# A change to a kernel

A Trainium2 kernel in raw Bass. Each change is traced through the code before it is run; then its result is given, and at the end why.

## The inputs

From the reference program:

~~~python
kernel_name = 'mk_hybrid_d1_jaxref_r8_99d317'
~~~

The reference program's inputs, by name, type and shape:

~~~text
L0_attn_a_x: float32 [16, 512, 128]
L0_attn_a_qkv_w: float32 [128, 384]
L0_attn_a_qkv_b: float32 [384]
L0_attn_a_out_w: float32 [128, 128]
L0_attn_a_out_b: float32 [128]
L0_attn_b_W_in: float32 [512, 128]
L0_attn_b_W_x: float32 [40, 256]
L0_attn_b_W_dt: float32 [256, 8]
L0_attn_b_b_dt: float32 [256]
L0_attn_b_A_log: float32 [256, 16]
L0_attn_b_W_bc: float32 [32, 256]
L0_attn_b_W_zy: float32 [256, 256]
L0_attn_b_W_mix: float32 [256, 256]
L0_attn_b_D: float32 [256]
L0_attn_b_ln_gamma: float32 [256]
L0_attn_b_ln_beta: float32 [256]
L0_attn_b_W_out: float32 [128, 256]
L0_ffn_router_w: float32 [8, 128]
L0_ffn_gate_w: float32 [8, 128, 256]
L0_ffn_gate_b: float32 [8, 256]
L0_ffn_up_w: float32 [8, 128, 256]
L0_ffn_up_b: float32 [8, 256]
L0_ffn_down_w: float32 [8, 256, 128]
L0_ffn_down_b: float32 [8, 128]
~~~

## The kernel

This version passes the check below. Parts that the changes do not touch are left out, as marked.

~~~python
from contextlib import ExitStack
import numpy as np
import concourse.bass as bass
from concourse import mybir
P = 128
F32 = mybir.dt.float32
U32 = mybir.dt.uint32
ALU = mybir.AluOpType
ACT = mybir.ActivationFunctionType
AX = mybir.AxisListType.X
B, T, DM = 16, 512, 128
TB = T // P
NH, HD = 16, 8
HG = 4
SCALE = HD ** -0.5
NE, DF = 8, 256
FB = DF // P
DI, NS, DR = 256, 16, 8
DB = DI // P
GC = 8
NG = DI // GC
NR = 32 // GC
ITERS, STEP, EPS = 8, 0.99, 1e-5
TH = T // 2
HB = TH // P
RING = (0, 1, 2, 4)
NHID, NPROD = 8, 8
LAG = 2
ORDER = [16 * h + NR * q + r for h in range(DB) for r in range(NR) for q in range(4)]
class Place:
    def __init__(self, seq, section, turn=0):
        self.seq, self.section, self.turn = seq, section, turn
class Signal:
    def __init__(self, sem, before, turn, behind, unit=1):
        self.sem, self.n, self.unit = sem, (before, turn, behind), unit
        self.seen = [0, 0, 0]
        self.total = before + ITERS * turn + behind
    def up(self, at):
        self.seen[at.section] += 1
        return self.unit
    def count(self, at, k):
        before, turn, _ = self.n
        skipped = (0, before, before + ITERS * turn)[at.section]
        value = at.seq * (self.total * self.unit) + (skipped + k) * self.unit
        return value + at.turn * (turn * self.unit) if at.section == 1 else value
    def last(self, at):
        return self.count(at, self.seen[at.section])
def hybrid_kernel(nc, t, out):
    with ExitStack() as ctx:
        sems = []
        def sb(name, shape, dt=F32):
            return ctx.enter_context(nc.sbuf_tensor(name, shape, dt))
        def signal(name, before=0, turn=0, behind=0, unit=1):
            s = Signal(ctx.enter_context(nc.semaphore(name)), before, turn, behind, unit)
            sems.append((name, s))
            return s
        ps = ctx.enter_context(nc.psum_tensor("ps", [P, 8, 512], F32))
        WEIGHTS = {
# ... lines 59 to 70 left out
        ident = w["ident"]
        eps = sb("eps", [P, 1])
        held = sb("held", [P, 32])
        gamma_s = sb("gamma_s", [P, DB])
        beta_s = sb("beta_s", [P, DB])
        decay = sb("decay", [P, NG])
        mix_y = sb("mix_y", [P, DB, DI])
        hend = sb("hend", [P, NG])
        mix_xd = sb("mix_xd", [P, DB, DI])
        mix_yd = sb("mix_yd", [P, DB, DI])
        x_in = sb("x_in", [P, TB, DM])
        x_res = sb("x_res", [P, TB, DM])
        x_out = sb("x_out", [P, TB, DM])
        xn = sb("xn", [P, TB, DM])
        xnT = sb("xnT", [P, T])
        stats = sb("stats", [P, TB, 6])
        meanvar = sb("meanvar", [P, TB, 2])
        std = sb("std", [P, TB])
        rstd = sb("rstd", [P, TB])
        nmr = sb("nmr", [P, TB])
# ... lines 91 to 93 left out
        def piece(n):
            at, used[0] = used[0], used[0] + n
            assert used[0] <= NG * T
            return region[:, at:at + n]
        work = sb("work", [P, (NHID + NPROD) * TH])
# ... lines 99 to 103 left out
        scr = third[:, 6144:10240]
        def ring(at, n):
            return work[:, at * T:(at + n) * T].rearrange("p (k t) -> p k t", t=T)
        kmask = piece(NH * T).rearrange("p (h t) -> p h t", h=NH)
# ... lines 108 to 114 left out
        QT = scr[:, 3584:4096]
        KT = work[:, 4 * T:5 * T]
# ... lines 117 to 122 left out
        rt = sb("rt", [P, 8, TB, NE])
        top = sb("top", [P, TB, 8])
        topi = sb("topi", [P, TB, 8], U32)
        topf = sb("topf", [P, TB, 8])
        rs = sb("rs", [P, 4, TB])
        cT = sb("cT", [NE, T])
        gs = ring(0, 2)
        hid = ring(2, 4).rearrange("p (e f) t -> p e f t", f=FB)
        acc = sb("acc", [P, TB, DM])
        xT = sb("xT", [P, DB, T])
        yT = sb("yT", [P, DB, T + 1])
        dtlow = sb("dtlow", [DR + 1, T])
        delta = sb("delta", [P, TB, DI])
        sp = [scr[:, 1024 * k:1024 * (k + 1)] for k in range(4)]
        bcs = sb("bcs", [P, HB, 2, NS])
        bcq = sb("bcq", [P, HB, 2, NS])
        b_norm = sb("b_norm", [P, HB, NS])
        c_norm = sb("c_norm", [P, HB, NS, GC])
# ... lines 141 to 152 left out
        loaded = ctx.enter_context(nc.semaphore("loaded"))
        prepared = ctx.enter_context(nc.semaphore("prepared"))
        prep_a = ctx.enter_context(nc.semaphore("prep_a"))
        prepared_v = ctx.enter_context(nc.semaphore("prepared_v"))
# ... lines 157 to 161 left out
        vchain = signal("vchain", 109, 16, 20)
        class Norm:
            def __init__(self, name, *n):
                self.var = signal(name + "_var", *n)
                self.std = signal(name + "_std", *n)
                self.xn = signal(name + "_xn", *n)
                self.turned = signal(name + "_turned", *n)
                self.xnT = signal(name + "_xnT", *n)
# ... lines 170 to 205 left out
        summed = signal("summed", NE, 0, NE)
        xT_done = signal("xT_done", 1)
        xT_copied = signal("xT_copied", 1)
        dt_done = signal("dt_done", 1)
        dt_copied = signal("dt_copied", 1)
        dl_done = signal("dl_done", 1)
        dl_copied = signal("dl_copied", 1)
        dl_neg = signal("dl_neg", 1)
        dl_exp = signal("dl_exp", 1)
        dl_w = signal("dl_w", 1)
        dl_ln = signal("dl_ln", 1)
        dl_ready = signal("dl_ready", 1)
        expanded = signal("expanded", 1)
# ... lines 219 to 252 left out
        bank = lambda n: ps[:, n, :]
        blocks = lambda n: ps[:, n, :].rearrange("p (b c) -> p b c", b=TB)
        wide = ps[:, 5:7, :].rearrange("p k c -> p (k c)").rearrange("p (b c) -> p b c", b=TB)
        du_groups = lambda tb: du[:, tb, :].rearrange("p (g c) -> p g c", c=GC)
        half5 = ps[:, 5, :].rearrange("p (b c) -> p b c", b=HB)
        half6 = ps[:, 6, :].rearrange("p (b c) -> p b c", b=HB)
# ... lines 259 to 261 left out
        def _(eng):
# ... lines 263 to 265 left out
            for name in WEIGHTS:
                eng.dma_start(w[name][:], t[name]).then_inc(loaded, 16)
            eng.dma_start(w_dt[0:DR, :], t["w_dt"]).then_inc(loaded, 16)
            eng.dma_start(w_dt[DR:DR + 1, :], t["b_dt"]).then_inc(loaded, 16)
            eng.dma_start(down_b[:], t["down_b"]).then_inc(stored.sem, 16)
            def load_experts():
                for dst, name in ((gate_w, "gate_w"), (up_w, "up_w"), (down_w, "down_w")):
                    eng.dma_start(dst, t[name]).then_inc(experts_loaded.sem, 16)
# ... lines 274 to 291 left out
        def _(eng):
            def turn_norm(at, n, dst):
                eng.wait_ge(n.xn.sem, n.xn.count(at, 1))
                for tb in range(TB):
                    mm = eng.transpose(dst[:, tb, :], xn[:, tb, :], ident[:])
                mm.then_inc(n.turned.sem, n.turned.up(at))
# ... lines 298 to 310 left out
                def score(u):
                    h, qb = divmod(u, TB)
                    if qb == 0:
                        eng.wait_ge(kmasked.sem, kmasked.count(at, h + 1))
                    if u == 0:
                        eng.wait_ge(qt_copied.sem, qt_copied.count(at, 1))
                    if u >= 3:
                        eng.wait_ge(exped.sem, exped.count(at, u - 2))
                    mm = eng.matmul(bank(u % 3), QT[:, qb * P:(qb + 1) * P], kmask[:, h, :],
                                    start=True, stop=True)
                    mm.then_inc(scored.sem, scored.up(at))
                def turn(u):
                    h, qb = divmod(u, TB)
                    eng.wait_ge(exped.sem, exped.count(at, u + 1))
                    if qb == 0 and h > 0:
                        eng.wait_ge(p_copied_v.sem, p_copied_v.count(at, h))
                        eng.wait_ge(p_copied_a.sem, p_copied_a.count(at, h))
                    for kb in range(TB):
                        mm = eng.transpose(ps[:, 3 + kb, qb * P:(qb + 1) * P],
                                           probs[:, u % 4, kb * P:(kb + 1) * P], ident[:])
                    if qb == TB - 1:
                        mm.then_inc(p_turned.sem, p_turned.up(at))
# ... lines 333 to 345 left out
                def turn_out(c):
                    eng.wait_ge(o_copied.sem, o_copied.count(at, c + 1))
                    for tb in range(TB):
                        mm = eng.transpose(blocks(7)[:, tb, :], oT[:, tb * P:(tb + 1) * P], ident[:])
                    mm.then_inc(o_turned.sem, o_turned.up(at))
# ... lines 351 to 377 left out
                def into(u):
                    e, f = divmod(u, FB)
                    if u >= 2:
                        eng.wait_ge(silued.sem, silued.count(at, u - 1))
                    mm = eng.matmul(bank(u % 2), gate_w[:, e, f * P:(f + 1) * P], xnT[:],
                                    start=True, stop=True)
                    mm.then_inc(gated.sem, gated.up(at))
                    if u >= 2:
                        eng.wait_ge(hidden.sem, hidden.count(at, u - 1))
                    mm = eng.matmul(bank(2 + u % 2), up_w[:, e, f * P:(f + 1) * P], xnT[:],
                                    start=True, stop=True)
                    mm.then_inc(upped.sem, upped.up(at))
                def down(e):
                    eng.wait_ge(hidden.sem, hidden.count(at, FB * (e + 1)))
                    if e >= 2:
                        eng.wait_ge(summed.sem, summed.count(at, e - 1))
                    for tb in range(TB):
                        for f in range(FB):
                            mm = eng.matmul(blocks(6 + e % 2)[:, tb, :],
                                            hid[:, e % 2, f, tb * P:(tb + 1) * P],
                                            down_w[:, e, f, :], start=(tb == 0 and f == 0),
                                            stop=(tb == TB - 1 and f == FB - 1))
                    mm.then_inc(downed.sem, downed.up(at))
# ... lines 401 to 418 left out
            def ssm_inputs(at):
# ... lines 420 to 429 left out
                mm.then_inc(dt_done.sem, dt_done.up(at))
                eng.wait_ge(dt_copied.sem, dt_copied.count(at, 1))
                for tb in range(TB):
                    mm = eng.matmul(wide[:, tb, :], dtlow[:, tb * P:(tb + 1) * P], w_dt[:],
                                    start=(tb % 2 == 0), stop=(tb % 2 == 1))
                mm.then_inc(dl_done.sem, dl_done.up(at))
                eng.wait_ge(dl_ready.sem, dl_ready.count(at, 1))
                eng.wait_ge(expanded.sem, expanded.count(at, 1))
                for g in range(NG):
                    if g >= 4:
                        eng.wait_ge(da_ready.sem, da_ready.count(at, g - 3))
                    for tb in range(TB):
                        mm = eng.transpose(blocks(RING[g % 4])[:, tb, :], group(tb // HB, tb % HB, g),
                                           ident[:])
                    mm.then_inc(dl_rep.sem, dl_rep.up(at))
            def group(hf, tb, g):
                return scan_in[:, hf, tb, g].rearrange("p n c -> p (n c)")
            def tokens(hf, tb, shift=1):
                at = (hf * HB + tb) * P + shift
                return slice(at, at + P)
            def front_x(at, hf, kf):
                for tb in range(HB):
                    for h in range(DB):
                        eng.matmul(ps[:, 7, tb * 32:(tb + 1) * 32], xT[:, h, tokens(hf, tb, 0)],
                                   w["w_x"][:, h, DR:DR + 2 * NS], start=(tb == 0 and h == 0),
                                   stop=False)
                for tb in range(HB):
                    for h in range(DB):
                        eng.matmul(half6[:, tb, :], xT[:, h, tokens(hf, tb, 0)], w["w_mix"][:, h, :],
                                   start=(tb == 0 and h == 0), stop=False)
            def front_y(at, hf, kf):
                eng.wait_ge(y_ready.sem, y_ready.count(at, kf + 1 if at.section else 1))
                for tb in range(HB):
                    for h in range(DB):
                        mm = eng.matmul(ps[:, 7, tb * 32:(tb + 1) * 32], yT[:, h, tokens(hf, tb, 0)],
                                        w["w_bc"][:, h, :], start=False,
                                        stop=(tb == HB - 1 and h == DB - 1))
                mm.then_inc(bc_done.sem, bc_done.up(at))
                for tb in range(HB):
                    for h in range(DB):
                        mm = eng.matmul(half6[:, tb, :], yT[:, h, tokens(hf, tb)], mix_y[:, h, :],
                                        start=False, stop=(tb == HB - 1 and h == DB - 1))
                mm.then_inc(u_done.sem, u_done.up(at))
            def front_c(at, hf, kf):
                eng.wait_ge(c_ready.sem, c_ready.count(at, kf + 1))
                for tb in range(HB):
                    mm = eng.transpose(ps[:, 7, TH + tb * P:TH + (tb + 1) * P],
                                       c_norm[:, tb].rearrange("p n c -> p (n c)"), ident[:])
                mm.then_inc(c_rep.sem, c_rep.up(at))
            def back_d(at, hf):
                for tb in range(HB):
                    for h in range(DB):
                        eng.matmul(half5[:, tb, :], xT[:, h, tokens(hf, tb, 0)], mix_xd[:, h, :],
                                   start=(tb == 0 and h == 0), stop=False)
                    for h in range(DB):
                        eng.matmul(half5[:, tb, :], yT[:, h, tokens(hf, tb)], mix_yd[:, h, :],
                                   start=False, stop=False)
            def back_z(at, hf, kb):
                eng.wait_ge(ysc_copied.sem, ysc_copied.count(at, kb + 1))
                for tb in range(HB):
                    for h in range(DB):
                        mm = eng.matmul(half5[:, tb, h * P:(h + 1) * P],
                                        yscT[:, h, tb * P:(tb + 1) * P], ident[:], start=False,
                                        stop=(tb == HB - 1 and h == DB - 1))
                mm.then_inc(z_done.sem, z_done.up(at))
            def back_v(at, hf, kb):
                eng.wait_ge(v_done.sem, v_done.count(at, kb + 1))
                for h in range(DB):
                    for tb in range(HB):
                        mm = eng.transpose(ps[:, 5, h * TH + tb * P:h * TH + (tb + 1) * P],
                                           vn[:, tb, h * P:(h + 1) * P], ident[:])
                mm.then_inc(vt_done.sem, vt_done.up(at))
            def sum_states(at, ks, k):
                eng.wait_ge(prod_done.sem, prod_done.count(at, NG // 2 * ks + 2 * k + 2))
                for s in range(4 * k, 4 * k + 4):
                    g = ORDER[s]
                    q, r, h = (g // NR) % 4, g % NR, g // 16
                    mm = eng.matmul(ps[32 * q:32 * q + 32, 3, h * TH:(h + 1) * TH],
                                    w["sel"][:, r, :], prod[:, s % NPROD, :],
                                    start=(r == 0), stop=(r == NR - 1))
                mm.then_inc(nsummed.sem, nsummed.up(at))
            def scan_unit(at, hf, ks, filled, kb, kf):
                other = 1 - hf
                follows = kb is not None
                for p in range(NG // 2):
# ... lines 515 to 525 left out
                    if follows and p < LAG:
                        sum_states(at, ks - 1, NG // 4 - LAG + p)
                    if p == 5 and follows:
                        eng.wait_ge(ysc_copied.sem, ysc_copied.count(at, ks + 1))
                    if p >= 5 and p % 2 == 1:
                        sum_states(at, ks, (p - 5) // 2)
                    if p == 2 and kf is not None:
                        front_x(at, other, kf)
                    if p == 3 and follows:
                        back_z(at, other, kb)
                    if p == 6 and follows:
                        back_v(at, other, kb)
                    if p == (8 if follows else 3) and kf is not None:
                        front_y(at, other, kf)
                    if p == (11 if follows else 6) and kf is not None:
                        front_c(at, other, kf)
                    if p == 14:
                        if kf is None:
                            eng.wait_ge(y_ready.sem, y_ready.count(at, 1))
                        back_d(at, hf)
                if kf is None:
                    for k in range(NG // 4 - LAG, NG // 4):
                        sum_states(at, ks, k)
            def ssm_output(at):
                eng.wait_ge(y_ready.sem, y_ready.count(at, 2))
                for e in range(DB):
                    eng.matmul(bank(e), w["w_in"][:, DI + e * P:DI + (e + 1) * P], xnT[:],
                               start=True, stop=False)
                    for h in range(DB):
                        mm = eng.matmul(bank(e), w["w_zy"][:, h, e * P:(e + 1) * P], yT[:, h, 0:T],
                                        start=False, stop=(h == DB - 1))
                mm.then_inc(z2_done.sem, z2_done.up(at))
                eng.wait_ge(gy_done.sem, gy_done.count(at, 1))
                for tb in range(TB):
                    for h in range(DB):
                        mm = eng.matmul(blocks(2)[:, tb, :], gy[:, h, tb * P:(tb + 1) * P],
                                        w["w_out"][:, h, :], start=(tb == 0 and h == 0),
                                        stop=(tb == TB - 1 and h == DB - 1))
                mm.then_inc(o2_done.sem, o2_done.up(at))
# ... lines 565 to 587 left out
        def _(eng):
            def root(at, n):
                eng.wait_ge(n.var.sem, n.var.count(at, 1))
                eng.activation(std[:], meanvar[:, :, 1], ACT.Sqrt, bias=eps[:]).then_inc(n.std.sem, n.std.up(at))
                eng.wait_ge(n.turned.sem, n.turned.count(at, 1))
                eng.activation(xnT[:], bank(4), ACT.Copy).then_inc(n.xnT.sem, n.xnT.up(at))
            def attention(at):
                root(at, n_att)
                eng.wait_ge(qk_turned.sem, qk_turned.count(at, 1))
                eng.activation(KT, bank(6), ACT.Copy).then_inc(kt_copied.sem, kt_copied.up(at))
                eng.activation(QT, bank(5), ACT.Copy).then_inc(qt_copied.sem, qt_copied.up(at))
                def exp(u):
                    eng.wait_ge(maxed.sem, maxed.count(at, u + 1))
                    if u >= 4 and u % TB == 0:
                        eng.wait_ge(p_turned.sem, p_turned.count(at, u // TB))
                    eng.activation(probs[:, u % 4, :], bank(u % 3), ACT.Exp,
                                                bias=nbias[:, u % 8:u % 8 + 1], scale=SCALE).then_inc(exped.sem, exped.up(at))
                def copy(h):
                    eng.wait_ge(p_turned.sem, p_turned.count(at, h + 1))
                    if h >= HG and h % HG == 0:
                        eng.wait_ge(pv_done.sem, pv_done.count(at, h // HG))
                    for kb in (2, 3):
                        ins = eng.activation(probsT[:, h % HG, kb, :], bank(3 + kb), ACT.Copy)
                    ins.then_inc(p_copied_a.sem, p_copied_a.up(at))
                def copy_out(c):
                    eng.wait_ge(pv_done.sem, pv_done.count(at, c + 1))
                    eng.activation(oT, bank(7), ACT.Copy).then_inc(o_copied.sem, o_copied.up(at))
                units = NH * TB
                for u in range(units + 8):
# ... lines 617 to 622 left out
                eng.wait_ge(a_turned.sem, a_turned.count(at, 1))
                eng.activation(attnT, bank(7), ACT.Copy).then_inc(a_copied.sem, a_copied.up(at))
            def mixture(at):
                root(at, n_moe)
                eng.wait_ge(r_shift.sem, r_shift.count(at, 1))
                eng.activation(rt[:, 1], rt[:, 0], ACT.Exp).then_inc(r_exp.sem, r_exp.up(at))
                def silu(u):
                    e, f = divmod(u, FB)
                    eng.wait_ge(gated.sem, gated.count(at, u + 1))
                    if u >= 2:
                        eng.wait_ge(hidden.sem, hidden.count(at, u - 1))
                    eng.activation(gs[:, u % 2, :], bank(u % 2), ACT.Silu,
                                                 bias=w["gate_b"][:, e, f:f + 1]).then_inc(silued.sem, silued.up(at))
                for u in range(4):
                    silu(u)
                eng.wait_ge(c_turned.sem, c_turned.count(at, 1))
                eng.activation(cT[:], ps[0:NE, 5, :], ACT.Copy).then_inc(comb_copied.sem, comb_copied.up(at))
                for u in range(4, NE * FB):
                    silu(u)
            def ssm_inputs(at):
                root(at, n_ssm)
                eng.wait_ge(xT_done.sem, xT_done.count(at, 1))
                eng.activation(
                    xT[:].rearrange("p h t -> p (h t)"),
                    ps[:, 5:7, :].rearrange("p h t -> p (h t)"), ACT.Copy).then_inc(xT_copied.sem, xT_copied.up(at))
                eng.wait_ge(dt_done.sem, dt_done.count(at, 1))
                eng.activation(dtlow[0:DR, :], ps[0:DR, 4, :], ACT.Copy).then_inc(dt_copied.sem, dt_copied.up(at))
                eng.wait_ge(dl_done.sem, dl_done.count(at, 1))
                eng.activation(
                    sp[0], ps[:, 5:7, :].rearrange("p h t -> p (h t)"), ACT.Copy).then_inc(dl_copied.sem, dl_copied.up(at))
                eng.wait_ge(dl_neg.sem, dl_neg.count(at, 1))
                eng.activation(sp[1], sp[1], ACT.Exp).then_inc(dl_exp.sem, dl_exp.up(at))
                eng.wait_ge(dl_w.sem, dl_w.count(at, 1))
                eng.activation(sp[3], sp[2], ACT.Ln).then_inc(dl_ln.sem, dl_ln.up(at))
                for g in range(NG):
                    eng.wait_ge(dl_rep.sem, dl_rep.count(at, g + 1))
                    eng.activation(da[:, g, :], bank(RING[g % 4]), ACT.Exp,
                                                   scale=decay[:, g:g + 1]).then_inc(da_ready.sem, da_ready.up(at))
            def front(at, hf, kf):
                eng.wait_ge(ss_done.sem, ss_done.count(at, kf + 1))
                eng.activation(nrm[:], ss[:], ACT.Sqrt).then_inc(nrm_done.sem, nrm_done.up(at))
                eng.wait_ge(c_rep.sem, c_rep.count(at, kf + 1))
                eng.activation(crep[:, hf, :], ps[:, 7, TH:T], ACT.Copy).then_inc(c_copied.sem, c_copied.up(at))
                eng.wait_ge(du_done.sem, du_done.count(at, kf + 1))
                eng.wait_ge(b_ready.sem, b_ready.count(at, kf + 1))
                for n in range(NS):
                    ins = eng.activation(scan_in[:, hf, 0, :, n, :], du_groups(0), ACT.Copy,
                                         scale=b_norm[:, 0, n:n + 1])
                ins.then_inc(filled_a.sem, filled_a.up(at))
            def back(at, hf, kb, last):
# ... lines 673 to 679 left out
                eng.activation(yscT[:].rearrange("p h t -> p (h t)"), bank(3),
                                                 ACT.Copy).then_inc(ysc_copied.sem, ysc_copied.up(at))
                eng.wait_ge(zvar.sem, zvar.count(at, kb + 1))
                eng.activation(std[:, 0:HB], meanvar[:, 0:HB, 1], ACT.Sqrt, bias=eps[:]).then_inc(zstd.sem, zstd.up(at))
# ... lines 684 to 694 left out
            def ssm_output(at):
                eng.wait_ge(z2_done.sem, z2_done.count(at, 1))
                eng.activation(gz.rearrange("p h t -> p (h t)"),
                                              ps[:, 0:2, :].rearrange("p h t -> p (h t)"), ACT.Silu).then_inc(z2_silu.sem, z2_silu.up(at))
            eng.wait_ge(loaded, 16 * n_loads)
            eng.activation(decay[:], w["a_log"][:], ACT.Exp).then_inc(prep_a, 1)
# ... lines 701 to 719 left out
        def _(eng):
            def hold(eng):
                holds.append(len(holds))
                eng.memset(held[:, holds[-1]:holds[-1] + 1], 0.0)
            holds = []
            def moments(at, src, done, nb=TB):
                for tb in range(nb):
                    ins = eng.bn_stats(stats[:, tb, :], src[:, tb, :])
                ins.then_inc(vchain.sem, vchain.up(at))
                eng.wait_ge(vchain.sem, vchain.last(at))
                hold(eng)
                for tb in range(nb):
                    ins = eng.bn_aggr(meanvar[:, tb, :], stats[:, tb, :])
                ins.then_inc(done.sem, done.up(at))
            def norm(at, n, src):
                moments(at, src, n.var)
                eng.wait_ge(n.std.sem, n.std.count(at, 1))
                eng.reciprocal(rstd[:], std[:]).then_inc(vchain.sem, vchain.up(at))
                eng.wait_ge(vchain.sem, vchain.last(at))
                for tb in range(TB):
                    ins = eng.tensor_scalar(xn[:, tb, :], src[:, tb, :], meanvar[:, tb, 0:1],
                                            rstd[:, tb:tb + 1], ALU.subtract, ALU.mult)
                ins.then_inc(n.xn.sem, n.xn.up(at))
# ... lines 743 to 776 left out
                def rowmax(u):
                    eng.wait_ge(scored.sem, scored.count(at, u + 1))
                    eng.tensor_reduce(smax[:, u % 8:u % 8 + 1], bank(u % 3), AX, ALU.max).then_inc(vchain.sem, vchain.up(at))
                    eng.wait_ge(vchain.sem, vchain.last(at))
                    eng.tensor_scalar(nbias[:, u % 8:u % 8 + 1], smax[:, u % 8:u % 8 + 1],
                                                   -SCALE, None, ALU.mult).then_inc(maxed.sem, maxed.up(at))
                def copy(h):
                    eng.wait_ge(p_turned.sem, p_turned.count(at, h + 1))
                    if h >= HG and h % HG == 0:
                        eng.wait_ge(pv_done.sem, pv_done.count(at, h // HG))
                    for kb in (0, 1):
                        ins = eng.tensor_copy(probsT[:, h % HG, kb, :], bank(3 + kb))
                    ins.then_inc(p_copied_v.sem, p_copied_v.up(at))
                def normalise(c):
                    eng.wait_ge(o_turned.sem, o_turned.count(at, c + 1))
                    o = blocks(7).rearrange("p b (j r) -> p b j r", r=32)
                    eng.reciprocal(rsum[:], o[:, :, :, HD]).then_inc(vchain.sem, vchain.up(at))
                    eng.wait_ge(vchain.sem, vchain.last(at))
                    dst = attn[:, :, c * HG * HD:(c + 1) * HG * HD].rearrange("p b (j r) -> p b j r", r=HD)
                    eng.tensor_tensor(
                        dst, o[:, :, :, 0:HD],
                        rsum[:].rearrange("p b (j o) -> p b j o", o=1).broadcast_to([P, TB, HG, HD]),
                        ALU.mult).then_inc(o_normed.sem, o_normed.up(at))
# ... lines 800 to 809 left out
            def mixture(at, dst, ready):
# ... lines 811 to 821 left out
                eng.wait_ge(vchain.sem, vchain.last(at))
                eng.tensor_tensor(rt[:, 2], rt[:, 1], per_token(rs[:, 2]), ALU.mult).then_inc(vchain.sem, vchain.up(at))
                eng.wait_ge(vchain.sem, vchain.last(at))
                hold(eng)
# ... lines 826 to 838 left out
                eng.tensor_tensor(
                    rt[:, 4], numbers, topf[:, :, 1:2].broadcast_to([P, TB, NE]), ALU.is_equal).then_inc(vchain.sem, vchain.up(at))
                eng.wait_ge(vchain.sem, vchain.last(at))
                eng.tensor_tensor(rt[:, 5], rt[:, 3], rt[:, 4], ALU.add).then_inc(vchain.sem, vchain.up(at))
                eng.wait_ge(vchain.sem, vchain.last(at))
                eng.tensor_tensor(rt[:, 6], rt[:, 5], rt[:, 2], ALU.mult).then_inc(vchain.sem, vchain.up(at))
                eng.wait_ge(vchain.sem, vchain.last(at))
                eng.tensor_reduce(rs[:, 3], rt[:, 6], AX, ALU.add).then_inc(vchain.sem, vchain.up(at))
                eng.wait_ge(vchain.sem, vchain.last(at))
                eng.tensor_scalar(rs[:, 1], rs[:, 3], 1e-9, None, ALU.add).then_inc(vchain.sem, vchain.up(at))
                eng.wait_ge(vchain.sem, vchain.last(at))
                eng.reciprocal(rs[:, 2], rs[:, 1]).then_inc(vchain.sem, vchain.up(at))
                eng.wait_ge(vchain.sem, vchain.last(at))
                eng.tensor_tensor(rt[:, 7], rt[:, 6], per_token(rs[:, 2]), ALU.mult).then_inc(r_comb.sem, r_comb.up(at))
                def hide(u):
                    e, f = divmod(u, FB)
                    eng.wait_ge(upped.sem, upped.count(at, u + 1))
                    eng.wait_ge(silued.sem, silued.count(at, u + 1))
                    if e >= 2 and f == 0:
                        eng.wait_ge(downed.sem, downed.count(at, e - 1))
                    eng.scalar_tensor_tensor(
                        out=hid[:, e % 2, f, :], in0=bank(2 + u % 2), scalar=w["up_b"][:, e, f:f + 1],
                        in1=gs[:, u % 2, :], op0=ALU.add, op1=ALU.mult).then_inc(hidden.sem, hidden.up(at))
                def add_expert(e):
                    eng.wait_ge(downed.sem, downed.count(at, e + 1))
                    to = dst if e == NE - 1 else acc
                    for tb in range(TB):
                        ins = eng.scalar_tensor_tensor(
                            out=to[:, tb, :], in0=blocks(6 + e % 2)[:, tb, :],
                            scalar=rt[:, 7, tb, e:e + 1], in1=acc[:, tb, :], op0=ALU.mult, op1=ALU.add)
                    ins.then_inc(summed.sem, summed.up(at))
                    if e == NE - 1:
                        return ins
                    eng.wait_ge(summed.sem, summed.count(at, e + 1))
                for u in range(4):
                    hide(u)
                eng.wait_ge(biased.sem, biased.count(at, 1))
                eng.tensor_tensor(acc[:], blocks(4), x_res[:], ALU.add).then_inc(vchain.sem, vchain.up(at))
                eng.wait_ge(vchain.sem, vchain.last(at))
                for e in range(NE):
                    if e == NE - 1 and ready is not None:
                        eng.wait_ge(stored.sem, stored.count(at, 1))
                    add_expert(e)
                    if e < NE - 2:
# ... lines 883 to 887 left out
            def ssm_inputs(at):
                norm(at, n_ssm, x_res)
                eng.wait_ge(dl_copied.sem, dl_copied.count(at, 1))
                eng.scalar_tensor_tensor(out=sp[1], in0=sp[0], scalar=-1.0, in1=sp[0],
                                                       op0=ALU.mult, op1=ALU.min).then_inc(dl_neg.sem, dl_neg.up(at))
                eng.wait_ge(dl_exp.sem, dl_exp.count(at, 1))
                eng.tensor_scalar(sp[2], sp[1], 1.0, None, ALU.add).then_inc(dl_w.sem, dl_w.up(at))
                eng.wait_ge(dl_w.sem, dl_w.count(at, 1))
                eng.scalar_tensor_tensor(out=sp[1], in0=sp[2], scalar=-1.0, in1=sp[1],
                                                          op0=ALU.add, op1=ALU.subtract).then_inc(vchain.sem, vchain.up(at))
                eng.wait_ge(vchain.sem, vchain.last(at))
                eng.wait_ge(dl_ln.sem, dl_ln.count(at, 1))
                eng.reciprocal(sp[2], sp[2]).then_inc(vchain.sem, vchain.up(at))
                eng.wait_ge(vchain.sem, vchain.last(at))
                eng.tensor_tensor(sp[1], sp[1], sp[2], ALU.mult).then_inc(vchain.sem, vchain.up(at))
                eng.wait_ge(vchain.sem, vchain.last(at))
                eng.tensor_tensor(sp[3], sp[3], sp[1], ALU.subtract).then_inc(vchain.sem, vchain.up(at))
                eng.wait_ge(vchain.sem, vchain.last(at))
                eng.scalar_tensor_tensor(
                    out=delta[:].rearrange("p b c -> p (b c)"), in0=sp[0], scalar=0.0, in1=sp[3],
                    op0=ALU.max, op1=ALU.add).then_inc(dl_ready.sem, dl_ready.up(at))
                eng.wait_ge(dl_ready.sem, dl_ready.count(at, 1))
                eng.memset(yT[:], 0.0).then_inc(y_ready.sem, y_ready.up(at))
                for tb in range(TB):
                    ins = eng.tensor_copy(
                        scan_in[:, tb // HB, tb % HB],
                        delta[:, tb, :].rearrange("p (g o c) -> p g o c", o=1, c=GC).broadcast_to([P, NG, NS, GC]))
                ins.then_inc(expanded.sem, expanded.up(at))
            def front_bc(at, hf, kf):
                eng.wait_ge(bc_done.sem, bc_done.count(at, kf + 1))
                eng.tensor_copy(bcs[:].rearrange("p b k n -> p (b k n)"),
                                                 ps[:, 7, 0:HB * 2 * NS]).then_inc(vchain.sem, vchain.up(at))
                eng.wait_ge(vchain.sem, vchain.last(at))
                eng.tensor_tensor(bcq[:], bcs[:], bcs[:], ALU.mult).then_inc(vchain.sem, vchain.up(at))
                eng.wait_ge(vchain.sem, vchain.last(at))
                eng.tensor_reduce(ss[:], bcq[:].rearrange("p b k n -> p (b k) n"),
                                                 AX, ALU.add).then_inc(ss_done.sem, ss_done.up(at))
            def front_norm(at, hf, kf):
                eng.wait_ge(nrm_done.sem, nrm_done.count(at, kf + 1))
                eng.tensor_scalar(rn[:], nrm[:], EPS, None, ALU.max).then_inc(vchain.sem, vchain.up(at))
                eng.wait_ge(vchain.sem, vchain.last(at))
                eng.reciprocal(rn[:], rn[:]).then_inc(vchain.sem, vchain.up(at))
                eng.wait_ge(vchain.sem, vchain.last(at))
                r = rn[:].rearrange("p (b k) -> p k b", k=2)
                eng.tensor_tensor(
                    c_norm[:], bcs[:, :, 1, :].rearrange("p b (n o) -> p b n o", o=1).broadcast_to([P, HB, NS, GC]),
                    r[:, 1].rearrange("p (b o q) -> p b o q", o=1, q=1).broadcast_to([P, HB, NS, GC]),
                    ALU.mult).then_inc(c_ready.sem, c_ready.up(at))
                eng.tensor_tensor(
                    b_norm[:], bcs[:, :, 0, :],
                    r[:, 0].rearrange("p (b o) -> p b o", o=1).broadcast_to([P, HB, NS]), ALU.mult).then_inc(b_ready.sem, b_ready.up(at))
            def front_du(at, hf, kf):
                eng.wait_ge(u_done.sem, u_done.count(at, kf + 1))
                eng.tensor_tensor(du[:], half6, delta[:, hf * HB:(hf + 1) * HB, :],
                                                 ALU.mult).then_inc(du_done.sem, du_done.up(at))
            def fill(at, hf, kf, ns):
                if ns[0] == 0:
                    eng.wait_ge(du_done.sem, du_done.count(at, kf + 1))
                    eng.wait_ge(b_ready.sem, b_ready.count(at, kf + 1))
                for n in ns:
                    ins = eng.tensor_scalar(scan_in[:, hf, 1, :, n, :], du_groups(1),
                                            b_norm[:, 1, n:n + 1], None, ALU.mult)
                if ns[-1] == NS - 1:
                    ins.then_inc(filled_v.sem, filled_v.up(at))
            def back_var(at, hf, kb):
                eng.wait_ge(z_done.sem, z_done.count(at, kb + 1))
                moments(at, half5, zvar, HB)
            def back_norm(at, hf, kb):
                eng.wait_ge(zstd.sem, zstd.count(at, kb + 1))
                eng.reciprocal(rstd[:, 0:HB], std[:, 0:HB]).then_inc(vchain.sem, vchain.up(at))
                eng.wait_ge(vchain.sem, vchain.last(at))
                eng.scalar_tensor_tensor(
                    out=nmr[:, 0:HB], in0=meanvar[:, 0:HB, 0], scalar=-1.0, in1=rstd[:, 0:HB],
                    op0=ALU.mult, op1=ALU.mult).then_inc(znmr.sem, znmr.up(at))
            def back_y(at, hf, kb):
                eng.wait_ge(vt_done.sem, vt_done.count(at, kb + 1))
                eng.wait_ge(ytmp_done.sem, ytmp_done.count(at, kb + 1))
                for h in range(DB):
                    ins = eng.scalar_tensor_tensor(
                        out=yT[:, h, hf * TH + 1:(hf + 1) * TH + 1], in0=ps[:, 5, h * TH:(h + 1) * TH],
                        scalar=gamma_s[:, h:h + 1], in1=ytmp[:, h, :], op0=ALU.mult, op1=ALU.add)
                ins.then_inc(y_ready.sem, y_ready.up(at))
            def scan_unit(at, hf, ks, kb, kf):
                other = 1 - hf
                follows = kb is not None
                for s in range(NG):
# ... lines 974 to 982 left out
                    if hf == 0 and s % NHID == NHID - 1:
                        eng.wait_ge(scanned.sem, scanned.count(at, NG * ks + s + 1))
                        eng.tensor_copy(hend[:, s - NHID + 1:s + 1], hst[:, :, TH - 1]
                                        ).then_inc(vchain.sem, vchain.up(at))
                        eng.wait_ge(vchain.sem, vchain.last(at))
                    if follows:
                        if s == 8:
                            back_var(at, other, kb)
                        if s == 11:
                            back_norm(at, other, kb)
                        if s == 14 and kf is not None:
                            back_y(at, other, kb)
                    if kf is not None:
                        if s == (18 if follows else 8):
                            front_bc(at, other, kf)
                        if s == (20 if follows else 11):
                            front_norm(at, other, kf)
                        if s == (23 if follows else 14):
                            front_du(at, other, kf)
                        if s >= 24:
                            fill(at, other, kf, (2 * s - 48, 2 * s - 47))
            def ssm_output(at):
                eng.wait_ge(z2_silu.sem, z2_silu.count(at, 1))
                eng.tensor_tensor(gy, gz, yT[:, :, 1:T + 1], ALU.mult).then_inc(gy_done.sem, gy_done.up(at))
                eng.wait_ge(o2_done.sem, o2_done.count(at, 1))
                eng.tensor_tensor(x_res[:], blocks(2), x_res[:], ALU.add).then_inc(x3_ready.sem, x3_ready.up(at))
                eng.wait_ge(x3_ready.sem, x3_ready.count(at, 1))
            eng.memset(eps[:], EPS)
# ... lines 1011 to 1016 left out
            ins = eng.tensor_scalar(mix_y[:], w["w_mix"][:], -1.0, None, ALU.mult)
            ins.then_inc(prepared_v, 1)
            eng.wait_ge(prepared_v, 1)
            for h in range(DB):
                ins = eng.tensor_tensor(mix_y[:, h, h * P:(h + 1) * P], mix_y[:, h, h * P:(h + 1) * P],
                                        ident[:], ALU.add)
            ins.then_inc(prepared_v, 1)
            eng.wait_ge(prepared_v, 2)
            for h in range(DB):
                eng.tensor_tensor(mix_xd[:, h, :], w["w_mix"][:, h, :], w["skip"][:], ALU.mult)
                ins = eng.tensor_tensor(mix_yd[:, h, :], mix_y[:, h, :], w["skip"][:], ALU.mult)
            ins.then_inc(prepared, 1)
            eng.wait_ge(prepared, 1)
            with eng.Fori(0, B) as b:
                at = Place(b, 0)
                attention(at)
# ... lines 1033 to 1053 left out
        def _(eng):
            def attention(at):
                eng.wait_ge(kt_copied.sem, kt_copied.count(at, 1))
                for h in range(NH):
                    eng.tensor_tensor(
                        kmask[:, h, :], KT, w["headmask"][:, h:h + 1].broadcast_to([P, T]), ALU.mult).then_inc(kmasked.sem, kmasked.up(at))
            def scan_unit(at, hf, ks, ready, carried):
                sums = NG // 4 * ks + (LAG if carried else 0)
                for p in range(NG // 2):
                    eng.wait_ge(scanned.sem, scanned.count(at, NG * ks + 2 * p + 2))
                    if p == 0:
                        eng.wait_ge(c_copied.sem, c_copied.count(at, ready))
                    if p % 2 == 0 and (p >= NPROD // 2 or carried):
                        eng.wait_ge(nsummed.sem, nsummed.count(at, sums + p // 2 - 1))
                    s = 2 * p % NHID
                    eng.tensor_tensor(
                        prod[:, s:s + 2, :], hst[:, s:s + 2, :],
                        crep[:, hf:hf + 1, :].broadcast_to([P, 2, TH]), ALU.mult).then_inc(prod_done.sem, prod_done.up(at))
            eng.wait_ge(loaded, 16 * n_loads)
            with eng.Fori(0, B) as b:
# ... lines 1074 to 1083 left out
def _rows(a):
    return np.ascontiguousarray(a.reshape(-1, P, a.shape[-1]).transpose(1, 0, 2))
def kernel(**inputs):
# ... lines 1087 to 1121 left out
    for name, v in arrays.items():
        v = np.ascontiguousarray(v)
        in_map["in_" + name] = v
        tensors[name] = nc.dram_tensor("in_" + name, v.shape, F32, kind="ExternalInput").ap()
    out = nc.dram_tensor("out", (B, T, DM), F32, kind="ExternalOutput").ap()
# ... lines 1127 to 1130 left out
~~~

## The check

Each version is built for the chip and then run in the instruction-level simulator with its race detector on. The run must end, and the outputs must be finite and agree with the reference within bounds. A version can fail by a data race, a semaphore race, a deadlock, NaN or inf, wrong values, a read of memory that it has not written, or a refusal by the build. The simulator fills memory that was never written with NaN and refuses most reads of bytes that still belong to an earlier tile.

## Change 1, to the kernel above

~~~diff
--- before.py
+++ after.py
@@ -76,12 +76,10 @@
         decay = sb("decay", [P, NG])
         mix_y = sb("mix_y", [P, DB, DI])
         hend = sb("hend", [P, NG])
-        mix_xd = sb("mix_xd", [P, DB, DI])
         mix_yd = sb("mix_yd", [P, DB, DI])
         x_in = sb("x_in", [P, TB, DM])
         x_res = sb("x_res", [P, TB, DM])
         x_out = sb("x_out", [P, TB, DM])
-        xn = sb("xn", [P, TB, DM])
         xnT = sb("xnT", [P, T])
         stats = sb("stats", [P, TB, 6])
         meanvar = sb("meanvar", [P, TB, 2])
@@ -126,11 +124,15 @@
         topf = sb("topf", [P, TB, 8])
         rs = sb("rs", [P, 4, TB])
         cT = sb("cT", [NE, T])
+        xn = work[:, 7 * T:8 * T].rearrange("p (b c) -> p b c", b=TB)
         gs = ring(0, 2)
         hid = ring(2, 4).rearrange("p (e f) t -> p e f t", f=FB)
-        acc = sb("acc", [P, TB, DM])
-        xT = sb("xT", [P, DB, T])
+        acc = work[:, 6 * T:7 * T].rearrange("p (b c) -> p b c", b=TB)
+        xT = ring(0, DB)
         yT = sb("yT", [P, DB, T + 1])
+        x_mixed = sb("x_mixed", [P, TB, DI])
+        x_skip = sb("x_skip", [P, TB, DI])
+        x_bc = sb("x_bc", [P, TB, 2 * NS])
         dtlow = sb("dtlow", [DR + 1, T])
         delta = sb("delta", [P, TB, DI])
         sp = [scr[:, 1024 * k:1024 * (k + 1)] for k in range(4)]
@@ -209,6 +211,9 @@
         dt_done = signal("dt_done", 1)
         dt_copied = signal("dt_copied", 1)
         dl_done = signal("dl_done", 1)
+        xmix_done = signal("xmix_done", 1)
+        x_mixed_v = signal("x_mixed_v", 1)
+        x_mixed_a = signal("x_mixed_a", 1)
         dl_copied = signal("dl_copied", 1)
         dl_neg = signal("dl_neg", 1)
         dl_exp = signal("dl_exp", 1)
@@ -433,8 +438,22 @@
                     mm = eng.matmul(wide[:, tb, :], dtlow[:, tb * P:(tb + 1) * P], w_dt[:],
                                     start=(tb % 2 == 0), stop=(tb % 2 == 1))
                 mm.then_inc(dl_done.sem, dl_done.up(at))
+                for tb in range(TB):
+                    for h in range(DB):
+                        eng.matmul(ps[:, 7, tb * 32:(tb + 1) * 32], xT[:, h, tb * P:(tb + 1) * P],
+                                   w["w_x"][:, h, DR:DR + 2 * NS], start=(tb == 0 and h == 0),
+                                   stop=(tb == TB - 1 and h == DB - 1))
+                for tb in range(TB):
+                    for h in range(DB):
+                        mm = eng.matmul(ps[:, tb // HB, (tb % HB) * DI:(tb % HB + 1) * DI],
+                                        xT[:, h, tb * P:(tb + 1) * P], w["w_mix"][:, h, :],
+                                        start=(tb % HB == 0 and h == 0),
+                                        stop=(tb % HB == HB - 1 and h == DB - 1))
+                mm.then_inc(xmix_done.sem, xmix_done.up(at))
                 eng.wait_ge(dl_ready.sem, dl_ready.count(at, 1))
                 eng.wait_ge(expanded.sem, expanded.count(at, 1))
+                eng.wait_ge(x_mixed_v.sem, x_mixed_v.count(at, 1))
+                eng.wait_ge(x_mixed_a.sem, x_mixed_a.count(at, 1))
                 for g in range(NG):
                     if g >= 4:
                         eng.wait_ge(da_ready.sem, da_ready.count(at, g - 3))
@@ -449,14 +468,11 @@
                 return slice(at, at + P)
             def front_x(at, hf, kf):
                 for tb in range(HB):
-                    for h in range(DB):
-                        eng.matmul(ps[:, 7, tb * 32:(tb + 1) * 32], xT[:, h, tokens(hf, tb, 0)],
-                                   w["w_x"][:, h, DR:DR + 2 * NS], start=(tb == 0 and h == 0),
-                                   stop=False)
+                    eng.matmul(ps[:, 7, tb * 32:(tb + 1) * 32], ident[:], x_bc[:, hf * HB + tb, :],
+                               start=(tb == 0), stop=False)
                 for tb in range(HB):
-                    for h in range(DB):
-                        eng.matmul(half6[:, tb, :], xT[:, h, tokens(hf, tb, 0)], w["w_mix"][:, h, :],
-                                   start=(tb == 0 and h == 0), stop=False)
+                    eng.matmul(half6[:, tb, :], ident[:], x_mixed[:, hf * HB + tb, :],
+                               start=(tb == 0), stop=False)
             def front_y(at, hf, kf):
                 eng.wait_ge(y_ready.sem, y_ready.count(at, kf + 1 if at.section else 1))
                 for tb in range(HB):
@@ -478,9 +494,8 @@
                 mm.then_inc(c_rep.sem, c_rep.up(at))
             def back_d(at, hf):
                 for tb in range(HB):
-                    for h in range(DB):
-                        eng.matmul(half5[:, tb, :], xT[:, h, tokens(hf, tb, 0)], mix_xd[:, h, :],
-                                   start=(tb == 0 and h == 0), stop=False)
+                    eng.matmul(half5[:, tb, :], ident[:], x_skip[:, hf * HB + tb, :],
+                               start=(tb == 0), stop=False)
                     for h in range(DB):
                         eng.matmul(half5[:, tb, :], yT[:, h, tokens(hf, tb)], mix_yd[:, h, :],
                                    start=False, stop=False)
@@ -643,7 +658,7 @@
                 root(at, n_ssm)
                 eng.wait_ge(xT_done.sem, xT_done.count(at, 1))
                 eng.activation(
-                    xT[:].rearrange("p h t -> p (h t)"),
+                    xT.rearrange("p h t -> p (h t)"),
                     ps[:, 5:7, :].rearrange("p h t -> p (h t)"), ACT.Copy).then_inc(xT_copied.sem, xT_copied.up(at))
                 eng.wait_ge(dt_done.sem, dt_done.count(at, 1))
                 eng.activation(dtlow[0:DR, :], ps[0:DR, 4, :], ACT.Copy).then_inc(dt_copied.sem, dt_copied.up(at))
@@ -654,6 +669,11 @@
                 eng.activation(sp[1], sp[1], ACT.Exp).then_inc(dl_exp.sem, dl_exp.up(at))
                 eng.wait_ge(dl_w.sem, dl_w.count(at, 1))
                 eng.activation(sp[3], sp[2], ACT.Ln).then_inc(dl_ln.sem, dl_ln.up(at))
+                eng.wait_ge(xmix_done.sem, xmix_done.count(at, 1))
+                eng.activation(x_bc[:].rearrange("p b c -> p (b c)"), ps[:, 7, 0:P], ACT.Copy)
+                eng.activation(x_mixed[:].rearrange("p b c -> p (b c)"),
+                               ps[:, 0:2, :].rearrange("p k c -> p (k c)"), ACT.Copy
+                               ).then_inc(x_mixed_a.sem, x_mixed_a.up(at))
                 for g in range(NG):
                     eng.wait_ge(dl_rep.sem, dl_rep.count(at, g + 1))
                     eng.activation(da[:, g, :], bank(RING[g % 4]), ACT.Exp,
@@ -873,7 +893,7 @@
                 for u in range(4):
                     hide(u)
                 eng.wait_ge(biased.sem, biased.count(at, 1))
-                eng.tensor_tensor(acc[:], blocks(4), x_res[:], ALU.add).then_inc(vchain.sem, vchain.up(at))
+                eng.tensor_tensor(acc, blocks(4), x_res[:], ALU.add).then_inc(vchain.sem, vchain.up(at))
                 eng.wait_ge(vchain.sem, vchain.last(at))
                 for e in range(NE):
                     if e == NE - 1 and ready is not None:
@@ -908,6 +928,10 @@
                     op0=ALU.max, op1=ALU.add).then_inc(dl_ready.sem, dl_ready.up(at))
                 eng.wait_ge(dl_ready.sem, dl_ready.count(at, 1))
                 eng.memset(yT[:], 0.0).then_inc(y_ready.sem, y_ready.up(at))
+                eng.wait_ge(xmix_done.sem, xmix_done.count(at, 1))
+                eng.tensor_tensor(x_skip[:], ps[:, 0:2, :].rearrange("p k (b c) -> p (k b) c", b=HB),
+                                  w["skip"][:].rearrange("p (o c) -> p o c", o=1).broadcast_to([P, TB, DI]),
+                                  ALU.mult).then_inc(x_mixed_v.sem, x_mixed_v.up(at))
                 for tb in range(TB):
                     ins = eng.tensor_copy(
                         scan_in[:, tb // HB, tb % HB],
@@ -1023,7 +1047,6 @@
             ins.then_inc(prepared_v, 1)
             eng.wait_ge(prepared_v, 2)
             for h in range(DB):
-                eng.tensor_tensor(mix_xd[:, h, :], w["w_mix"][:, h, :], w["skip"][:], ALU.mult)
                 ins = eng.tensor_tensor(mix_yd[:, h, :], mix_y[:, h, :], w["skip"][:], ALU.mult)
             ins.then_inc(prepared, 1)
             eng.wait_ge(prepared, 1)
~~~

### Trace

1. The diff, hunk by hunk.
- Buffers: `mix_xd` and the separate `xn` tensor go. `xn` becomes `work[:, 7*T:8*T]`, `acc` becomes `work[:, 6*T:7*T]`, `xT` becomes `ring(0, DB)`, which is `work[:, 0:1024]`. New: `x_mixed` and `x_skip` [128,4,256], `x_bc` [128,4,32].
- Signals: `xmix_done`, `x_mixed_v`, `x_mixed_a`, one count per batch each.
- PE `ssm_inputs`: new matmuls into bank 7 columns 0:128 and banks 0 and 1, then two new waits before the transposes.
- PE `front_x` and `back_d`: the xT products become identity matmuls over `x_bc`, `x_mixed`, `x_skip`, into banks 7, 6, 5.
- ACT `ssm_inputs`: `xT` spelling; two copies out of bank 7 and banks 0:2.
- DVE: `acc` spelling; new `x_skip` product; the `mix_xd` preparation removed.

2. Space. Removed per partition: 2048 (`mix_xd`) + 2048 (`xn`) + 2048 (`acc`) + 4096 (`xT`) = 10240 bytes. Added: 4096 + 4096 + 512 = 8704 bytes. The total shrinks. `work` is (8+8)·256 = 4096 columns, and 8·T = 4096, so the last view ends exactly at its end.

3. Views within `work` during the mixture. `gs` is columns 0:1024, `hid` 1024:3072, `acc` 3072:3584, `xn` 3584:4096. These are disjoint, so the in-place `acc` sums do not meet `hid` or `gs`. `acc` is written whole by `eng.tensor_tensor(acc, blocks(4), x_res[:], ALU.add)`, followed by a `vchain` wait, before `add_expert` reads it.

4. Does `xT` survive until its last read? ACT writes it after `xT_done`. Printed readers are now only the new matmuls in `ssm_inputs`; the dt product sits in lines left out, before `dt_done`, which precedes them on PE. `front_x` and `back_d` no longer name `xT`. The definitions of `hst` and `prod` are left out; the name and size of `work` suggest they fill it. The DVE scan could therefore overwrite `xT`. DVE first passes `eng.wait_ge(xmix_done.sem, xmix_done.count(at, 1))`, and that increment is on the last `xT` matmul; the Trainium skill states that matmuls complete in program order. The scan is therefore after every printed read.

5. Does writing `xT` clobber a live `gs`? ACT reaches it after `root(at, n_ssm)`, which waits for `n.var` from DVE, and DVE has by then finished the mixture's `hide` calls, the readers of `gs`. Closed by that wait.

6. `xn` at 7T. In `norm`, DVE writes all four blocks, PE transposes after `n.xn`, and ACT copies `xnT` after `n.turned`. Before the ssm norm the mixture has no other use of 7T (step 3). Before the second mixture's norm, `prod` may have held these columns: its PE reads precede `ssm_output` on the PE queue, and DVE reaches the norm only after `o2_done` and `x3_ready`. For the next batch's attention norm, the mixture again leaves 7T alone. GpSimd `prod` writes follow `scanned`, long after `turned`. Other attention views of `work` are in left-out lines and in attention's left-out part; the printed one, `KT`, is 4T:5T. Attention data derived from `xnT` comes after the transposes, so only a constant filled before the norm could suffer, and none is printed.

7. PE into bank 7 and banks 0, 1. For bank 7: tb 0, h 0 has `start` true and clears the bank; tb 0, h 1 adds; tb 1, h 0 goes to columns 32:64, whose bits are clear, and overwrites; tb 3 ends at column 128. For banks 0 and 1: tb 0 starts bank 0 at 0:256, tb 1 uses 256:512 with clear bits, tb 2 starts bank 1, tb 3 closes it. Each group stays in one bank of 512 fp32. Earlier readers of these banks, `silu` (0, 1) and `add_expert` (7), precede the ssm norm through `hidden`, `summed` and DVE order. The live banks here are 4, 5 and 6, so no reader meets these writes.

8. After them, transposes go to `RING` banks 0, 1, 2, 4. PE waits `x_mixed_v` and `x_mixed_a` first. DVE puts `x_mixed_v` on the only DVE read of banks 0:2. ACT puts `x_mixed_a` on its second copy; the bank 7 copy is earlier on ACT, whose queue the Trainium skill gives as strict FIFO. So the wait covers `x_bc` being written as well.

9. ACT and DVE both read banks 0:2 after the same `xmix_done`. Is that a bank conflict? The Trainium skill's PSUM page says simultaneous reads by two engines on a bank and quadrant collide too. No semaphore orders the two reads. On the schedule: ACT arrives straight after its Ln, copies 128 then 1024 elements, about 1.5 µs. DVE must wait `dl_ln`, then do reciprocal, two `tensor_tensor`, one `scalar_tensor_tensor`, each over 1024 columns with waits, and a memset of 1026 columns, about 5 µs. The PE product (sixteen small matmuls) starts at `dl_done`, while the copy, Exp and Ln chain passes between engines, so it should be ready by the Ln. The reads then fall apart in time, and neither alters bytes. This remains a risk, not a found failure.

10. Deadlock. PE issues the new matmuls after `dl_done` with no new wait, then waits `dl_ready`, `expanded`, and the two new signals. ACT waits `xmix_done` after Ln; DVE waits it after `dl_ready` and the memset. Neither waits on PE beyond `xmix_done`, so there is no cycle. Each new signal is raised once with `before=1`, so batch b waits for b+1: values 1, 2, ..., 16.

11. Shapes and values. `ps[:, 0:2, :].rearrange("p k (b c) -> p (k b) c", b=HB)` has strides 512 and 256 with b = 2, which merge to one stride of 256 and count 4. `w["skip"]` is [128,256], as its use against `mix_y[:, h, :]` shows, and broadcasts over four blocks. Scaling output columns by `skip` equals scaling `w_mix` columns, so `x_skip` is what `mix_xd` gave. One PSUM input plus one SBUF input is legal on VectorE.

12. `front_x`: `ident.T @ x_bc[:, hf*HB+tb]` starts bank 7 at tb 0, and tb 1 overwrites clear bits; `front_y` accumulates with `start=False`. Bank 6 is the same. `back_d`: tb 0 starts bank 5, the two yT products add, then tb 1's `x_skip` lands on clear bits in columns 256:512. Indices hf*2+tb run 0 to 3. All three sources were waited for in step 8. Next-batch rewrites follow `xmix_done`, which PE raises after the earlier batch's reads.

13. Removing `mix_xd` leaves the loop's last instruction, the `mix_yd` product, carrying `prepared`, so the preparation count stands. No printed line still reads `mix_xd`.

14. Weighing. No certain fault was found. The riskiest new access is `xT` under the scan ring, closed by DVE's wait on `xmix_done`. The remaining doubts are the unordered reads of banks 0 and 1 by ACT and DVE, and unseen attention views of `work`. The forecast is a pass.

Verdict before the run: it passes the check (chance of passing: 82 in 100).

### Result

The version failed with a data race.

~~~text
PsumBankConflict: PSUM bank conflict (core 0): DVE READ(ps) and the earlier Activation READ(ps) both use PSUM bank 0, partitions 0-31, and nothing orders them: the earlier instruction is Activation instruction #135 and engine DVE is only synchronized with Activation instructions through #133.
Prior Instruction I-2978 : ACT Activation out=[dt.float32@x_mixed_set:[[1024, 128], [1, 1024]]] in=[dt.float32@ps_set:[[4096, 128], [1, 1024]], 0, 1, 0] func=ActivationFunctionType.Copy  update:S[x_mixed_a]++1
Current Instruction I-4301 : DVE TensorTensor wait:S[xmix_done]>=R[DVE_tmp_3351] out=[dt.float32@x_skip_set:[[1024, 128], [1, 1024]]] in=[dt.float32@ps_set:[[4096, 128], [1, 1024]], dt.float32@w_skip_set:[[256, 128], [0, 4], [1, 256]]] op=AluOpType.mult  update:S[x_mixed_v]++1
~~~

## Trying a fix

Step 9 found this fault: Activation instruction #135, I-2978, and the DVE I-4301 both read bank 0 after `xmix_done`, and DVE knows Activation only through #133. DVE must wait for `x_mixed_a`, ordering both shared banks; no reverse wait is needed.

~~~diff
--- before.py
+++ after.py
@@ -930,4 +930,5 @@
                 eng.memset(yT[:], 0.0).then_inc(y_ready.sem, y_ready.up(at))
                 eng.wait_ge(xmix_done.sem, xmix_done.count(at, 1))
+                eng.wait_ge(x_mixed_a.sem, x_mixed_a.count(at, 1))
                 eng.tensor_tensor(x_skip[:], ps[:, 0:2, :].rearrange("p k (b c) -> p (k b) c", b=HB),
                                   w["skip"][:].rearrange("p (o c) -> p o c", o=1).broadcast_to([P, TB, DI]),
~~~

The wait puts DVE's read after Activation's copy of banks 0 and 1. Activation needs only the earlier `dl_w` and `xmix_done` for that copy, so no cycle arises. No increment is added, and the next one of `x_mixed_a` follows `x_mixed_v` through PE. The remaining risk is a hidden fault where the moved `xn`, `acc` or `xT` meets an attention view of `work` in left-out lines. Chance of passing: 86 in 100.

The patched version passed the check.

The run confirms that the added wait cures the fault: ACT's copy now comes before DVE's read, which gives up their overlap. "DVE must wait for `x_mixed_a`" is too strong: ACT could instead wait for `x_mixed_v` before its `x_mixed` copy, an order that no run tested. The `xmix_done` wait kept on DVE is now implied by `x_mixed_a`. The patched version was not run on a chip.

## Why change 1 failed

The rule that decides the case is in the message and on the PSUM page of the Trainium skill: two engines that access one bank and quadrant must be ordered, reads against reads included. A shared wait on the producer orders each reader behind PE and leaves the readers free of each other.

Before the change, the printed `ssm_inputs` gave banks 0 and 1 one reader: ACT's Exp into `da`, after `dl_rep`. DVE read no PSUM there, so no pair of readers needed an order.

A chip is exposed: the skill page reports a `PSUM_COLLISION` error and mostly wrong data for reads that overlap. Whether these two would overlap in time was not run.

The trace in hindsight. Step 9 went wrong after it found the exact pair and said "No semaphore orders the two reads". It then called the pair "a risk, not a found failure" on guessed durations: "The reads then fall apart in time, and neither alters bytes." Estimated timing was taken as order, although the check runs with the race detector on and fails a version by a data race. Its "neither alters bytes" also misses that colliding readers mostly get wrong data, and its "about 5 µs" is an estimate that no run gives.

Step 14 then ranked `xT` as the riskiest access and demoted the certain fault to a doubt. Step 8 is right that PE waits for both readers, but that orders PE behind them and not the readers between themselves.

The patched version keeps both PSUM reads and adds the one order that step 9 had found missing.

To carry over. When a change gives a PSUM bank a second reader on another engine, and the two reads share a quadrant, look for a semaphore, or a chain of them, that leads from the end of one read to the start of the other; a shared wait on the producer and a gap in estimated time are not an order.
